# A change to a kernel

A Trainium2 kernel in raw Bass. Each change is traced through the code before it is run; then its result is given, and at the end why.

## The inputs

From the reference program:

~~~python
kernel_name = 'mk_hybrid_d1_jaxref_r8_308b24'
~~~

The reference program's inputs, by name, type and shape:

~~~text
L0_attn_a_x: float32 [4, 1024, 128]
L0_attn_a_w_qkv: float32 [128, 384]
L0_attn_a_w_proj: float32 [128, 128]
L0_attn_b_wq: float32 [128, 128]
L0_attn_b_bq: float32 [128]
L0_attn_b_wk: float32 [128, 128]
L0_attn_b_bk: float32 [128]
L0_attn_b_wv: float32 [128, 128]
L0_attn_b_bv: float32 [128]
L0_attn_b_wo: float32 [128, 128]
L0_attn_b_bo: float32 [128]
L0_attn_b_rot_cos: float32 [512, 4]
L0_attn_b_rot_sin: float32 [512, 4]
L0_ffn_router_w: float32 [8, 128]
L0_ffn_w1_all: float32 [8, 128, 128]
L0_ffn_w2_all: float32 [8, 128, 128]
~~~

## The kernel

This version passes the check below. Parts that the changes do not touch are left out, as marked.

~~~python
from contextlib import ExitStack
import numpy as np
import concourse.bass as bass
from concourse import mybir
F32 = mybir.dt.float32
BF16 = mybir.dt.bfloat16
U32 = mybir.dt.uint32
ALU = mybir.AluOpType
ACT = mybir.ActivationFunctionType
AX = mybir.AxisListType
P = 128
BATCH, T, C = 4, 1024, 128
HEADS = 16
D = C // HEADS
TOKENS = BATCH * T
TILES = TOKENS // P
CHUNK = 512
CT = CHUNK // P
CHUNKS = TOKENS // CHUNK
EXPERTS = 8
EPS = 1e-5
SCALE = float(np.float32(D) ** np.float32(-0.5))
PARTS = 3
PRODUCTS = PARTS * PARTS * D
MROW = 96
KROWS = MROW + PARTS
QUAD = 4
QUADS = HEADS // QUAD
KB = T // P
HT = T // HEADS
VW = D + 1
# ... lines 32 to 37 stand in the diff
def apart(engine, passed):
    engine.sem_inc(passed, 1)
def chunks(engine, steps, ahead=1):
    pairs = (CHUNKS - 1 - ahead) // 2
    steps(0, 0)
    with engine.Fori(0, pairs) as i:
        for k in (1, 2):
            steps(i, k)
    for k in range(2 * pairs + 1, CHUNKS):
        steps(0, k)
def follows(i, k, ahead=1):
    return not isinstance(i, int) or 2 * i + k + ahead < CHUNKS
def tile(X, i, k, u):
    return X[:, bass.ds(i * (2 * CHUNK) + (k * CHUNK + u * C), C)]
def layer_norm(sb, sem, X, xn, normed, transposed, passed, scaled_by_act):
    stats = sb("stats", [P, 2, CT, 6], F32)
    mv = sb("mv", [P, 2, CT, 2], F32)
    std = sb("std", [P, 2, CT], F32)
    rstd = sb("rstd", [P, 2, CT], F32)
    measured = sem("measured")
    merged = sem("merged")
    var_ready = sem("var_ready")
    std_ready = sem("std_ready")
    rstd_ready = sem("rstd_ready")
    centred = sem("centred")
    def take_stats(dve, i, k):
        p = k % 2
        if k >= 2:
            dve.wait_ge(normed, i * (2 * CT) + CT * (k - 1))
        for u in range(CT):
            dve.bn_stats(stats[:, p, u, :], tile(X, i, k, u)).then_inc(measured, 1)
        dve.wait_ge(measured, i * (2 * CT) + CT * (k + 1))
        apart(dve, passed)
        for u in range(CT):
            dve.bn_aggr(mv[:, p, u, :], stats[:, p, u, :]).then_inc(merged, 1)
        dve.wait_ge(merged, i * (2 * CT) + CT * (k + 1))
        dve.tensor_scalar(std[:, p, :], mv[:, p, :, 1], EPS, None, ALU.add).then_inc(var_ready, 1)
    def take_root(act, i, k):
        act.wait_ge(var_ready, i * 2 + (k + 1))
        act.activation(std[:, k % 2, :], std[:, k % 2, :], ACT.Sqrt).then_inc(std_ready, 1)
    def invert(dve, i, k):
        dve.wait_ge(std_ready, i * 2 + (k + 1))
        dve.reciprocal(rstd[:, k % 2, :], std[:, k % 2, :]).then_inc(rstd_ready, 1)
    def centre(pool, i, k):
# ... lines 82 to 85 left out
        x = X[:, bass.ds(i * (2 * CHUNK) + k * CHUNK, CHUNK)].rearrange("p (u c) -> p u c", c=C)
# ... lines 87 to 101 left out
STORES = 16 * 2 * PARTS
def load_quad(sp, Q, K, qk_parts, loaded, causal, b, q):
    for i in range(PARTS):
        for s, buf in enumerate((Q[q], K[q])):
            for j in range(PARTS):
                part = i if s == 0 else j
                row = (PARTS * i + j) * D
                if causal:
                    src = qk_parts[s][part].rearrange("(g d) t -> d g t", d=D)[
                        :, QUAD * q:QUAD * (q + 1), bass.ds(b * T, T)]
                else:
                    src = qk_parts[s][part].rearrange("h (d g) t -> d h (g t)", d=D)[
                        :, bass.ds(b * HEADS + QUAD * q, QUAD), :]
                dst = buf[row:row + D, :].rearrange("p (j t) -> p j t", t=T)
                sp.dma_start(dst, src).then_inc(loaded[q], 16)
def project(nc, outer, name, X, W, V, qk_parts, parts, stored, ident, early, arrivals={}, load_inputs=None,
            before=None, weights_ready=None, after=None):
# ... lines 119 to 122 left out
    with ExitStack() as ctx:
        def sb(n, shape, dt):
            return ctx.enter_context(nc.sbuf_tensor(f"{name}_{n}", shape, dt))
        def psum(n, shape, dt=F32):
            return ctx.enter_context(nc.psum_tensor(f"{name}_{n}", shape, dt))
        def sem(n):
            return outer.enter_context(nc.semaphore(f"{name}_{n}"))
# ... lines 130 to 139 left out
        passed = sem("passed")
        take_stats, take_root, invert, centre, scale = layer_norm(
            sb, sem, X, xn, normed, transposed, passed, True)
# ... lines 143 to 154 left out
        def _(sp):
            if load_inputs is not None:
                load_inputs(sp)
            for p in range(2):
                sp.sem_inc(stored[p], 16)
            def steps(i, k):
                p = k % 2
                sp.wait_ge(part3, i * 4 + (2 * k + 2 + 4))
                for s in range(2):
                    for r in range(PARTS):
# ... lines 165 to 171 left out
                        sp.dma_start(dst, src).then_inc(stored[p], 16)
                if isinstance(i, int) and k == CHUNKS - 3:
                    for c in range(2):
                        sp.wait_ge(stored[c], STORES + 16)
                    early(sp)
            chunks(sp, steps, 2)
        @block.gpsimd
        def _(pool):
# ... lines 180 to 188 left out
            def steps(i, k):
# ... lines 190 to 199 left out
            chunks(pool, steps, 2)
            third_parts(0, CHUNKS - 1)
        @block.scalar
        def _(act):
# ... lines 204 to 217 left out
            def steps(i, k):
# ... lines 219 to 235 left out
            chunks(act, steps, 2)
            second_parts(0, CHUNKS - 1)
        @block.vector
        def _(dve):
# ... lines 240 to 256 left out
            if before is not None:
                before(dve)
            stats_of(0, 1)
            invert(dve, 0, 1)
            def steps(i, k):
# ... lines 262 to 266 left out
                for s in range(2):
# ... lines 268 to 270 left out
                    if rope:
                        half = slice(p * CHUNK, (p + 1) * CHUNK)
                        for w, (to, table) in enumerate(((full, W["cos"]), (turned, W["sin"]))):
# ... lines 274 to 289 left out
            chunks(dve, steps, 2)
            rests(0, CHUNKS - 1)
            if after is not None:
                after(dve)
        @block.tensor
        def _(pe):
            pe.sem_inc(v_ready, 2)
            def transpose(i, k):
                pe.wait_ge(normed, i * (2 * CT) + (CT * k + CT))
                if k:
                    pe.wait_ge(xT_ready, i * 2 + k)
                for u in range(CT):
                    last = pe.transpose(psT[:, flat(u)], xn[:, k % 2, flat(u)], ident)
                last.then_inc(transposed, 1)
            transpose(0, 0)
            if weights_ready is not None:
                pe.wait_ge(*weights_ready)
            def steps(i, k):
                p = k % 2
                pe.wait_ge(xT_ready, i * 2 + (k + 1))
                for w, side in enumerate(sides):
# ... lines 311 to 328 left out
            chunks(pe, steps)
def feed_forward(nc, outer, name, X, W, ident, out_dma):
    with ExitStack() as ctx:
        def sb(n, shape, dt):
            return ctx.enter_context(nc.sbuf_tensor(f"{name}_{n}", shape, dt))
        def psum(n, shape, dt=F32):
            return ctx.enter_context(nc.psum_tensor(f"{name}_{n}", shape, dt))
        def sem(n):
            return outer.enter_context(nc.semaphore(f"{name}_{n}"))
# ... lines 338 to 348 left out
        at = sb("at", [P, CT, 2], F32)
# ... lines 350 to 361 left out
        passed = sem("passed")
        take_stats, take_root, invert, centre, scale = layer_norm(
            sb, sem, X, xn, normed, transposed, passed, False)
# ... lines 365 to 377 left out
        if out_dma is not None:
            @block.sync
            def _(sp):
                def steps(i, k):
                    sp.wait_ge(added, i * (2 * E * CT) + ((k + 1) * E * CT + CT * YS))
                    out_dma(sp, i, k, out_stored)
                chunks(sp, steps)
                sp.wait_ge(out_stored, 32 * CHUNKS)
        @block.gpsimd
        def _(pool):
            centre(pool, 0, 0)
            scale(pool, 0, 0)
            def steps(i, k):
# ... lines 391 to 393 left out
            chunks(pool, steps)
        @block.scalar
        def _(act):
# ... lines 397 to 411 left out
            def steps(i, k):
# ... lines 413 to 425 left out
            chunks(act, steps)
            square(0, E * CHUNKS - 1)
        @block.vector
        def _(dve):
# ... lines 430 to 432 left out
            def find_top(i, k):
# ... lines 434 to 438 left out
                apart(dve, passed)
# ... lines 440 to 446 left out
                dve.tensor_copy(at[:, :, :], top_at[:, :, 0:2]).then_inc(gate_step, 1)
                dve.wait_ge(gate_step, base + 10)
                for c in range(2):
                    dve.tensor_tensor(chosen[:, c, :, :], W["iota"], wide(at[:, :, c]),
                                      ALU.is_equal).then_inc(gate_step, 1)
            def weigh(i, k):
# ... lines 453 to 470 left out
            weigh(0, 0)
            def steps(i, k):
                if follows(i, k):
                    take_stats(dve, i, k + 1)
                if k > 0:
                    weigh(i, k)
                for e in range(E):
# ... lines 478 to 480 left out
                    for u in range(CT):
                        x = tile(X, i, k, u)
# ... lines 483 to 488 left out
            chunks(dve, steps)
        @block.tensor
        def _(pe):
            pe.sem_inc(y_ready, HS)
            def transpose(i, k):
                pe.wait_ge(normed, i * (2 * CT) + (CT * k + CT))
                for u in range(CT):
                    last = pe.transpose(psT[:, flat(u)], xn[:, k % 2, flat(u)], ident)
                last.then_inc(transposed, 1)
            def route(i, k):
                pe.wait_ge(xT_ready, i * 2 + (k + 1))
                for u in range(CT):
                    mm = pe.matmul(psR[:, u * E:(u + 1) * E], xT[:, k % 2, flat(u)], W["router"],
                                   start=True, stop=True)
                mm.then_inc(routed, 1)
            def outputs(i, n):
                pe.wait_ge(hidden_ready, i * (2 * E) + (n + 1 + 2))
                pe.wait_ge(added, i * (2 * E * CT) + (n * CT + CT))
                for u in range(CT):
                    mm = pe.matmul(psY[:, n % YS, flat(u)], hidden[:, n % HS, flat(u)], W["w2"][:, n % E, :],
                                   start=True, stop=True)
                mm.then_inc(y_ready, 1)
            transpose(0, 0)
            route(0, 0)
            def steps(i, k):
                for e in range(E):
                    n = E * k + e
                    pe.wait_ge(relued, i * (2 * E) + (n + 1))
                    pe.matmul(psH[:, n % PH, :], W["w1"][:, e, :], xT[:, k % 2, :], start=True, stop=True
                              ).then_inc(h_ready, 1)
                    if n >= LAG:
                        outputs(i, n - LAG)
                    if e == XT_AT and follows(i, k):
                        transpose(i, k + 1)
                    if e == ROUTE_AT and follows(i, k):
                        route(i, k + 1)
            chunks(pe, steps)
            for n in range(E * CHUNKS - LAG, E * CHUNKS):
                outputs(0, n)
USES = ("max", "turn_max", "turn_out", "turn_batch", "project")
def uses(steps):
    return sum(s[0] in USES for s in steps)
def max_units(causal):
    units = []
    for qt in range(KB):
        keys = P * (qt + 1) if causal else T
        for half in range(-(-keys // CHUNK)):
            n = min(CHUNK, keys - CHUNK * half)
            heads = min(QUAD, CHUNK // n) if n != 3 * P else 1
# ... lines 538 to 569 stand in the diff
                steps.append(("turn_batch", (s - 8) // 2))
            if project and s in (13, 15):
                steps.append(("project", (s - 13) // 2))
            if s == first_half + 9:
                steps.append(("turn_out", 0, 0))
# ... lines 575 to 587 stand in the diff
        self.start = {r: sum(uses(plans[x]) for x in plans if x < r) for r in plans}
    def ready(self, b, r, use):
        return b * self.per_round + (self.base + self.start[r] + use)
    def slot(self, r, use):
        return (self.start[r] + use) % MAX_SLOTS
    def freed(self, b, r, use):
        at = self.start[r] + use
        if at >= MAX_SLOTS:
            return b * self.per_round + (self.base + at + 1 - MAX_SLOTS)
        return b * self.per_round + self.base if self.base else None
def attend(nc, outer, name, causal, X, V, Q, K, qk_parts, stored, loaded, w_out, bias_out, ident, ident_bf, mask, x_dram, max_dram):
    with ExitStack() as ctx:
        def sb(n, shape, dt):
            return ctx.enter_context(nc.sbuf_tensor(f"{name}_{n}", shape, dt))
        def psum(n, shape, dt=F32):
            return ctx.enter_context(nc.psum_tensor(f"{name}_{n}", shape, dt))
        def sem(n):
            return outer.enter_context(nc.semaphore(f"{name}_{n}"))
# ... lines 606 to 615 stand in the diff
        out_nT = sb("out_nT", [P, 2, CHUNK], F32)
        psA = psum("psA", [P, MAX_SLOTS, CHUNK])
        psB = psum("psB", [P, SCORE_SLOTS, CHUNK])
        psO = psum("psO", [P, CHUNK])
        NLOAD = 2 * PARTS * PARTS
        set_up = sem("set_up")
        values_ready = sem("values_ready")
        a_ready = sem("a_ready")
        a_free = sem("a_free")
        b_ready = sem("b_ready")
        exp_done = sem("exp_done")
        masked = sem("masked")
        c_done = sem("c_done")
        out_copied = sem("out_copied")
        neg_ready = sem("neg_ready")
        max_step = sem("max_step")
        MAX_STEPS = 4
        rows_stored = sem("rows_stored")
        rows_loaded = sem("rows_loaded")
        inverted = sem("inverted")
        x_stored = sem("x_stored")
        x_loaded = sem("x_loaded")
# ... lines 638 to 652 stand in the diff
        middle = Round(round_plans, uses(first_plan), PER_ROUND)
        end = Round(last_plans, uses(first_plan), PER_ROUND)
        def rounds(engine, quad):
            quad(first, 0, 0)
            with engine.Fori(0, BATCH - 1) as b:
                for r in range(1, QUADS + 1):
                    quad(middle, b, r)
            for r in range(1, QUADS + 1):
                quad(end, BATCH - 1, r)
        def exists(rnd, r, by):
            return rnd is not end or r + by < QUADS
        def batch_quad(b, r):
            return b + r // QUADS, r % QUADS
        def span(buf, rows, j, start, n):
            return buf[0:rows, j * T + start:j * T + start + n]
        def behind(h, kb):
            return max(0, P * kb - CHUNK * h) if causal else 0
        block = ctx.enter_context(nc.Block())
        @block.sync
        def _(sp):
            def load(b, q):
                load_quad(sp, Q, K, qk_parts, loaded, causal, b, q)
            load(0, 1)
            if x_dram is not None:
                sp.dma_start(x_dram.rearrange("(t p) c -> p t c", p=P),
                             X[:, :].rearrange("p (t c) -> p t c", c=C)).then_inc(x_stored, 16)
                sp.wait_ge(x_stored, 16)
                for b in range(BATCH):
                    for g in range(2):
                        sp.dma_start(X[g * HT:(g + 1) * HT, b * KB * C:(b + 1) * KB * C]
                                     .rearrange("p (k c) -> p k c", c=C),
                                     x_order(x_dram, b, g)).then_inc(x_loaded, 16)
            def quad(rnd, b, r):
                if rnd.base:
                    sp.wait_ge(a_ready, rnd.ready(b, r, 0))
                if rnd is first:
                    for p in range(2):
                        sp.wait_ge(stored[p], STORES * (CHUNKS // 2) + 16)
                if exists(rnd, r, 2):
                    load(*batch_quad(b, r + 2))
                use = 0
                for step in rnd.plans[r]:
# ... lines 695 to 705 stand in the diff
        def _(pool):
            def copy_values(b, q):
                if causal:
                    src = V[:, bass.ds(b * P, P), :].rearrange("p (k h) w -> p k h w", h=HEADS)[
                        :, :, QUAD * q:QUAD * (q + 1), :]
                    dst = values[:, q % 2].rearrange("p (k j) w -> p k j w", j=QUAD)
                else:
# ... lines 713 to 732 stand in the diff
                if exists(rnd, r, 1):
                    if rnd.base:
                        pool.wait_ge(c_done, b * (QUADS * G) + (r * G + WEIGHT_GROUPS))
                        apart(pool, passed)
                    copy_values(*batch_quad(b, r + 1))
                unit = 0
                for step in rnd.plans[r]:
                    if step[0] == "scores":
                        if causal and step[2] >= 4 * step[1]:
                            pool.wait_ge(exp_done, b * (QUADS * U) + (r * U + unit + 1 + SCORE_SLOTS))
                            apart(pool, passed)
                            w = weights[:, unit % (QUAD * WEIGHT_GROUPS), 0:P]
# ... lines 745 to 752 stand in the diff
                        x = X[:, bass.ds(i * CHUNK, CHUNK)].rearrange("p (t c) -> p t c", c=C)
                        pool.tensor_tensor(x, x, bias_out.unsqueeze(1).broadcast_to([P, CT, C]), ALU.add
                                           ).then_inc(x_biased, 1)
            rounds(pool, quad)
        @block.scalar
        def _(act):
            act.sem_inc(exp_done, SCORE_SLOTS)
            act.sem_inc(out_copied, 1)
            def copy_out(rnd, b, r, h, back):
                act.wait_ge(c_done, b * (QUADS * G) + ((r - back) * G + (G if h else G_HALF) + WEIGHT_GROUPS))
                if rnd.base:
                    act.wait_ge(a_ready, rnd.ready(b, r, 0))
                act.copy(out_T[:, h, :], psO[:, :]).then_inc(out_copied, 1)
            def quad(rnd, b, r):
                unit = 0
                if rnd is end and r == QUADS:
                    copy_out(rnd, b, r, 1, 1)
                for step in rnd.plans[r]:
                    if step[0] != "scores":
                        continue
                    _, h, kb, j = step
                    n = CHUNK - behind(h, kb)
                    act.wait_ge(b_ready, b * (QUADS * U) + (r * U + unit + 1))
                    if j == 0:
                        act.wait_ge(c_done, b * (QUADS * G) + (r * G + unit // QUAD + 1))
                    act.activation(weights[:, unit % (QUAD * WEIGHT_GROUPS), 0:n],
                                   psB[:, unit % SCORE_SLOTS, 0:n], ACT.Exp, scale=SCALE
                                   ).then_inc(exp_done, 1)
                    if unit == QUAD * (G_HALF + 1):
                        copy_out(rnd, b, r, 0, 0)
                    if unit == 0 and rnd.base:
                        copy_out(rnd, b, r, 1, 1)
                    unit += 1
            rounds(act, quad)
        @block.vector
        def _(dve):
            dve.memset(psO[:, :], 0.0).then_inc(set_up, 1)
            dve.memset(maxima[:, :, :, :], NEG).then_inc(set_up, 1)
            dve.wait_ge(set_up, 2)
            def quad(rnd, b, r):
                use = 0
                for step in rnd.plans[r]:
                    kind = step[0]
                    if kind not in USES:
                        continue
                    bank = psA[:, rnd.slot(r, use), :]
                    use += 1
                    dve.wait_ge(a_ready, rnd.ready(b, r, use))
                    if kind == "max":
                        s = (r + step[1]) % 2
                        j, heads, qt, half, n, _ = units[step[2]]
                        dve.tensor_reduce(
# ... lines 805 to 817 stand in the diff
                        y = bank.rearrange("p (t j w) -> p t j w", t=CT, j=QUAD)
                        dve.reciprocal(inverse[:, h, :, :], y[:, :, :, D]).then_inc(inverted, 1)
                        dve.wait_ge(inverted, b * (2 * QUADS) + (2 * (r - back) + h + 1))
                        dve.tensor_tensor(
                            out_n[:, CT * h:CT * (h + 1), q * QUAD * D:(q + 1) * QUAD * D]
                            .rearrange("p t (j d) -> p t j d", d=D),
                            y[:, :, :, 0:D], inverse[:, h, :, :].unsqueeze(3).broadcast_to([P, CT, QUAD, D]),
                            ALU.mult).then_inc(a_free, 1)
                    elif kind == "turn_batch":
                        dve.tensor_copy(out_nT[:, step[1], :], bank).then_inc(a_free, 1)
                    elif kind == "project":
                        if x_dram is not None:
                            dve.wait_ge(x_biased, TOKENS // CHUNK)
                        x = X[:, bass.ds(b * T + step[1] * CHUNK, CHUNK)]
                        dve.tensor_tensor(x, x, bank, ALU.add).then_inc(a_free, 1)
            rounds(dve, quad)
        @block.tensor
        def _(pe):
            pe.sem_inc(c_done, WEIGHT_GROUPS)
            pe.wait_ge(set_up, 2)
            def quad(rnd, b, r):
                use = unit = group = diag = 0
                turned = {}
                for step in rnd.plans[r]:
                    kind = step[0]
                    if kind in USES:
                        if rnd.freed(b, r, use) is not None:
                            pe.wait_ge(a_free, rnd.freed(b, r, use))
                        bank = psA[:, rnd.slot(r, use), :]
                        use += 1
                    if kind == "max":
                        _, by, k = step
                        q = (r + by) % QUADS
                        if k == 0:
                            pe.wait_ge(loaded[q], b * (16 * NLOAD) + 16 * NLOAD * ((r + by) // QUADS + 1))
                        j, heads, qt, half, n, diagonal = units[k]
                        for jj in range(heads):
                            to = bank[:, jj * n:(jj + 1) * n]
                            mm = pe.matmul(to, span(Q[q], MROW, j + jj, P * qt, P),
                                           span(K[q], MROW, j + jj, CHUNK * half, n), start=True, stop=not diagonal)
                            if diagonal:
# ... lines 859 to 867 stand in the diff
                        pe.wait_ge(out_copied, b * (2 * QUADS) + (2 * (r - back) + h + 2))
                        for u in range(CT):
                            mm = pe.transpose(bank[:, flat(u)], out_T[:, h, flat(u)], ident)
                        mm.then_inc(a_ready, 1)
                        out_use = use
                    elif kind == "turn_batch":
                        if step[1] == 0:
                            pe.wait_ge(a_free, rnd.ready(b, r, out_use))
                        for u in range(CT):
                            mm = pe.transpose(bank[:, flat(u)], out_n[:, CT * step[1] + u, :], ident)
                        mm.then_inc(a_ready, 1)
                        turned[step[1]] = use
                    elif kind == "project":
                        pe.wait_ge(a_free, rnd.ready(b, r, turned[step[1]]))
                        for u in range(CT):
                            mm = pe.matmul(bank[:, flat(u)], out_nT[:, step[1], flat(u)], w_out,
                                           start=True, stop=True)
                        mm.then_inc(a_ready, 1)
# ... lines 886 to 893 stand in the diff
                                  span(Q[q], KROWS, j, CHUNK * h + n0, CHUNK - n0),
                                  start=True, stop=True).then_inc(b_ready, 1)
                        unit += 1
                    elif kind == "weigh":
                        _, h, kb = step
                        n0 = behind(h, kb)
                        pe.wait_ge(exp_done, b * (QUADS * U) + (r * U + QUAD * (group + 1) + SCORE_SLOTS))
                        if causal and kb >= 4 * h:
                            diag += QUAD
                            pe.wait_ge(masked, b * (QUADS * DIAG) + (r * DIAG + diag))
                        if group == 0:
                            pe.wait_ge(values_ready, b * QUADS + (r + 1))
                        if kb == 0:
                            pe.wait_ge(out_copied, b * (2 * QUADS) + (2 * r + h + 1))
                        last_kb = 4 * h + 3 if causal else KB - 1
                        for j in range(QUAD):
                            mm = pe.matmul(psO[32 * j:32 * j + VW, n0:CHUNK],
                                           values[:, r % 2, QUAD * kb + j if causal else KB * j + kb, :],
                                           weights[:, (QUAD * group + j) % (QUAD * WEIGHT_GROUPS), 0:CHUNK - n0],
                                           start=(kb == 0), stop=(kb == last_kb))
                        mm.then_inc(c_done, 1)
                        group += 1
            rounds(pe, quad)
def x_order(dram, b, g):
    return dram.rearrange("(b t k g) c -> b g t k c", b=BATCH, t=HT, k=KB)[b, g]
def layer(nc, x, w_qkv, w_proj, wq_t, bq, wk_t, bk, wv_t, bv, wo_t, bo, rot_cos, rot_sin, router_t, w1, w2,
# ... lines 920 to 926 stand in the diff
            return ctx.enter_context(nc.sbuf_tensor(n, shape, dt))
        def sem(n):
            return ctx.enter_context(nc.semaphore(n))
        X = sb("X", [P, TILES * C])
        V = sb("V", [P, TILES * HEADS, VW])
        ident = sb("ident", [P, P])
        ident_bf = sb("ident_bf", [P, P], BF16)
        mask = sb("mask", [P, P])
        mask_bf = sb("mask_bf", [P, P], BF16)
        wqkv = sb("wqkv", [P, 3 * C])
        turned = sb("turned_w", [P, 2, HEADS, D])
        wproj = sb("wproj", [P, C])
        wb = sb("wb", [P, 4, C])
        bv_sb = sb("bv_sb", [P, CHUNK])
        bo_sb = sb("bo_sb", [P, C])
        cols = sb("cols", [P, 4])
        squares = sb("squares", [P, 2])
        gains = sb("gains", [P, 2])
        router = sb("router", [P, EXPERTS])
        w1_sb = sb("w1_sb", [P, EXPERTS, C])
        w2_sb = sb("w2_sb", [P, EXPERTS, C])
        iota_sb = sb("iota_sb", [P, CT * EXPERTS])
        Q = [sb(f"Q{s}", [P, QUAD * T], BF16) for s in range(QUADS)]
        K = [sb(f"K{s}", [P, QUAD * T], BF16) for s in range(QUADS)]
        cos = sb("cos", [P, T])
        sin = sb("sin", [P, T])
        prepared = sem("prepared")
        x_tiles = x.rearrange("b (t p) c -> p (b t) c", p=P)
        def load_x(first, last):
            return (X[:, first * CHUNK:last * CHUNK].rearrange("p (t c) -> p t c", c=C),
                    x_tiles[:, first * CT:last * CT, :])
        def half(to, of, h):
            return to[:, h * CHUNK:(h + 1) * CHUNK], of[:, h * CHUNK:(h + 1) * CHUNK]
        groups = [("x0_loaded", [load_x(0, 1), (ident[:, :], identity)]),
                  ("first_loaded", [(wqkv[:, :], w_qkv), half(cos, rope_cos, 0), half(sin, rope_sin, 0)]),
                  ("second_loaded", [load_x(1, 2), half(cos, rope_cos, 1), half(sin, rope_sin, 1)]),
                  ("x_loaded", [load_x(2, CHUNKS)]),
                  ("rest_loaded", [
                      (mask[:, :], causal_mask), (cols[:, 0:1], bq), (cols[:, 1:2], bk), (cols[:, 2:3], rot_cos),
                      (cols[:, 3:4], rot_sin), (wproj[:, :], w_proj), (router[:, :], router_t),
                      (w1_sb[:, :, :], w1.rearrange("e c d -> c e d")), (w2_sb[:, :, :], w2.rearrange("e d c -> d e c")),
                      (iota_sb[:, :], iota), (wb[:, 0, :], wq_t), (wb[:, 1, :], wk_t), (wb[:, 2, :], wv_t),
                      (wb[:, 3, :], wo_t), (bv_sb[:, :], bv), (bo_sb[:, :], bo)] + [
                      (buf[PRODUCTS:last, :].bitcast(U32), zeros_ones[0:last - PRODUCTS, :])
                      for bufs, last in ((Q, MROW), (K, KROWS)) for buf in bufs])]
        loaded = [(sem(n), loads) for n, loads in groups]
        arrived = [(signal, 16 * len(loads)) for signal, loads in loaded]
        def load_inputs(sp):
            for signal, loads in loaded:
                for to, of in loads:
                    sp.dma_start(to, of).then_inc(signal, 16)
# ... lines 978 to 985 left out
        def prepare_rest(dve):
            dve.wait_ge(*arrived[4])
            dve.tensor_copy(ident_bf[:, :], ident[:, :]).then_inc(prepared, 1)
# ... lines 989 to 996 left out
        parts = sb("qk_split", [P, 2, 2, PARTS * CHUNK], BF16)
        def signals(name):
            return ([sem(f"{name}_stored{p}") for p in range(2)], [sem(f"{name}_loaded{q}") for q in range(QUADS)])
        def first_loads(qk, loaded, causal):
            def early(sp):
                load_quad(sp, Q, K, qk, loaded, causal, 0, 0)
            return early
        stored_a, loaded_a = signals("a")
        stored_b, loaded_b = signals("b")
        project(nc, ctx, "pa", X, {
# ... lines 1007 to 1011 left out
        attend(nc, ctx, "aa", True, X, V, Q, K, qk_a, stored_a, loaded_a, wproj[:, :], None, ident[:, :],
               ident_bf[:, :], mask_bf[:, :], None, max_dram)
        feed_forward(nc, ctx, "fa", X, experts, ident[:, :], None)
        project(nc, ctx, "pb", X, {
# ... lines 1016 to 1018 left out
        attend(nc, ctx, "ab", False, X, V, Q, K, qk_b, stored_b, loaded_b, wb[:, 3, :], bo_sb[:, :], ident[:, :],
               ident_bf[:, :], mask_bf[:, :], x_dram, max_dram)
        def store(sp, i, k, signal):
            p = k % 2
            for g in range(2):
                rows = out.rearrange("b (t k g) c -> g t b k c", t=HT, k=KB)[g][
                    :, bass.ds(i + k // 2, 1), CT * p:CT * p + CT, :]
                sp.dma_start(rows, X[g * HT:(g + 1) * HT, bass.ds(i * T + k * CHUNK, CHUNK)]
                             .rearrange("p (o k c) -> p o k c", o=1, c=C)).then_inc(signal, 16)
        feed_forward(nc, ctx, "fb", X, experts, ident[:, :], store)
def kernel(**inputs):
# ... lines 1030 to 1043 left out
    arrays = {
# ... lines 1045 to 1065 left out
        "zeros_ones": np.repeat(np.array([0] * (MROW - PRODUCTS) + [0x3F803F80] * PARTS, dtype=np.uint32)[:, None],
# ... lines 1067 to 1071 left out
    args = [nc.dram_tensor(f"in_{n}", v.shape, mybir.dt.from_np(v.dtype), kind="ExternalInput").ap()
            for n, v in arrays.items()]
    out = nc.dram_tensor("out", (BATCH, T, C), F32, kind="ExternalOutput").ap()
# ... lines 1075 to 1077 left out
~~~

## The check

Each version is built for the chip and then run in the instruction-level simulator with its race detector on. The run must end, and the outputs must be finite and agree with the reference within bounds. A version can fail by a data race, a semaphore race, a deadlock, NaN or inf, wrong values, a read of memory that it has not written, or a refusal by the build. The simulator fills memory that was never written with NaN and refuses most reads of bytes that still belong to an earlier tile.

## Change 1, to the kernel above

~~~diff
--- before.py
+++ after.py
@@ -32,6 +32,9 @@
 NEG = -1.0e30
 SCORE_SLOTS = 4
 WEIGHT_GROUPS = 2
+EARLY = {True: 32, False: 8}
+OPENING = {True: 0.0, False: 0.36}
+LEAD = {True: 0.34, False: 0.0}
 MAX_SLOTS = 3
 def flat(n):
     return slice(n * C, (n + 1) * C)
@@ -538,32 +541,62 @@
             for j in range(0, QUAD, heads):
                 units.append((j, heads, qt, half, n, causal and CHUNK * half + n == keys))
     return units
-def quad_steps(causal, previous, project, ahead):
-    lead = 0.34 if causal else 0.22
+def half_ends(causal):
+    units = max_units(causal)
+    return [sum(u[2] < CT for u in units) - 1, len(units) - 1]
+def early_units(causal):
+    return min(half_ends(causal)[0] + 1 + EARLY[causal], len(max_units(causal)))
+def shares(units):
+    at = [0]
+    for u in units:
+        at.append(at[-1] + u[1] * u[4] + 40)
+    return [x / at[-1] for x in at]
+def quad_steps(causal, opening, previous, project, following):
+    lead = LEAD[causal]
     lag = 6 if causal else 4
     groups = [(h, kb) for h in range(2) for kb in range(4 * (h + 1) if causal else KB)]
     first_half = QUAD * sum(h == 0 for h, _ in groups)
+    total = QUAD * len(groups)
     costs = [CHUNK - (max(0, P * kb - CHUNK * h) if causal else 0) for h, kb in groups]
+    done = [sum(costs[s // QUAD] for s in range(n + 1)) / (QUAD * sum(costs)) for n in range(total)]
     units = max_units(causal)
-    at = [0.0]
-    for u in units:
-        at.append(at[-1] + u[1] * u[4] + 40)
-    at = [x / at[-1] for x in at]
-    steps, done, turn_at = [], 0.0, None
-    following = [(1, k, at[k] - lead) for k in range(len(units))] + [(2, k, at[k] + 1 - lead) for k in range(len(units))]
-    following = [f for f in following if f[0] <= ahead and 0 <= f[2] < 1]
+    ends = half_ends(causal)
+    at = shares(units)
+    def step_at(part):
+        return next(s for s in range(total) if done[s] > part + 1e-9)
+    maxima = {s: [] for s in range(total)}
+    turns = {}
+    def put(by, k, part):
+        s = step_at(part)
+        maxima[s].append(("max", by, k))
+        if k in ends:
+            at_step = s + lag
+            if at_step < total:
+                turns[at_step] = ("turn_max", by, ends.index(k))
+    own = 0.0
+    if opening:
+        own = OPENING[causal]
+        first, start = ends[0] + 1, early_units(causal)
+        for k in range(start, len(units)):
+            put(0, k, own * (at[k] - at[first]) / (1 - at[first]))
+    for k in range(len(units)):
+        part = at[k] - lead
+        if part >= 0 and following >= 1:
+            put(1, k, own + (1 - own) * part)
+        if part < 0 and following >= 2:
+            put(2, k, 1 + part)
+        if k in ends:
+            by, s = (1, step_at(1 + part)) if part < 0 else (0, step_at(part))
+            if s + lag >= total and by <= following and (by or not opening):
+                turns[s + lag - total] = ("turn_max", by, ends.index(k))
+    steps = []
     for g, (h, kb) in enumerate(groups):
         for j in range(QUAD):
             s = QUAD * g + j
             steps.append(("scores", h, kb, j))
-            done += costs[g] / (QUAD * sum(costs))
-            while following and following[0][2] < done - 1e-9:
-                by, k, _ = following.pop(0)
-                steps.append(("max", by, k))
-                if by == 1 and k == len(units) - 1:
-                    turn_at = s + lag
-            if s == turn_at:
-                steps.append(("turn_max", 1))
+            steps += maxima[s]
+            if s in turns:
+                steps.append(turns[s])
             if previous and s == 4:
                 steps.append(("turn_out", 1, 1))
             if project and s in (8, 10):
@@ -575,13 +608,17 @@
         if g >= 1:
             steps.append(("weigh",) + groups[g - 1])
     steps.append(("weigh",) + groups[-1])
-    assert not following and (turn_at is None or turn_at < QUAD * len(groups))
     return steps
 def first_steps(causal):
-    steps = [("max", 0, k) for k in range(len(max_units(causal)))]
-    started = {s[2] for s in quad_steps(causal, False, False, 1) if s[0] == "max" and s[1] == 1}
-    early = [("max", 1, k) for k in range(len(max_units(causal))) if k not in started]
-    return steps + early[:4] + [("turn_max", 0)] + early[4:]
+    units = max_units(causal)
+    ends = half_ends(causal)
+    first = ends[0] + 1
+    own = [("max", 0, k) for k in range(early_units(causal))]
+    ahead = [("max", 1, k) for k, part in enumerate(shares(units)[:-1]) if part < LEAD[causal]]
+    steps = own[:first + 4] + [("turn_max", 0, 0)] + own[first + 4:]
+    if ("max", 0, ends[1]) in own:
+        return steps + ahead[:4] + [("turn_max", 0, 1)] + ahead[4:]
+    return steps + ahead
 class Round:
     def __init__(self, plans, base, per_round):
         self.plans, self.base, self.per_round = plans, base, per_round
@@ -606,10 +643,12 @@
         values = sb("values", [P, 2, KB * QUAD, VW], F32)
         weights = sb("weights", [P, QUAD * WEIGHT_GROUPS, CHUNK], F32)
         maxima = sb("maxima", [P, 2, QUAD * KB, 2], F32)
-        neg_max = sb("neg_max", [P, 2, QUAD * KB], F32)
-        max_rest = sb("max_rest", [P, 2, QUAD * KB], F32)
-        max_parts = sb("max_parts", [P, 2, PARTS, QUAD * KB], BF16)
-        max_rows = sb("max_rows", [P, 2, P], BF16)
+        QM = QUAD * CT
+        M = PARTS * QM
+        neg_max = sb("neg_max", [P, 2, 2, QM], F32)
+        max_rest = sb("max_rest", [P, 2, 2, QM], F32)
+        max_parts = sb("max_parts", [P, 2, 2, PARTS, QM], BF16)
+        max_rows = sb("max_rows", [P, 2, 2, P], BF16)
         out_T = sb("out_T", [P, 2, CHUNK], F32)
         inverse = sb("inverse", [P, 2, CT, QUAD], F32)
         out_n = sb("out_n", [P, KB, C], F32)
@@ -638,15 +677,16 @@
         x_biased = sem("x_biased")
         passed = sem("passed")
         units = max_units(causal)
-        groups = [s for s in quad_steps(causal, False, False, 0) if s[0] == "weigh"]
+        ends = half_ends(causal)
+        groups = [s for s in quad_steps(causal, False, False, False, 0) if s[0] == "weigh"]
         G = len(groups)
         U = QUAD * G
         G_HALF = sum(s[1] == 0 for s in groups)
         DIAG = QUAD * KB
         assert U % (QUAD * WEIGHT_GROUPS) == 0 and U % SCORE_SLOTS == 0
-        first_plan = first_steps(causal) + quad_steps(causal, False, False, 2)
-        round_plans = {r: quad_steps(causal, True, r == QUADS, 2) for r in range(1, QUADS + 1)}
-        last_plans = {r: quad_steps(causal, True, False, min(2, QUADS - 1 - r)) for r in range(1, QUADS)}
+        first_plan = first_steps(causal) + quad_steps(causal, True, False, False, 2)
+        round_plans = {r: quad_steps(causal, False, True, r == QUADS, 2) for r in range(1, QUADS + 1)}
+        last_plans = {r: quad_steps(causal, False, True, False, min(2, QUADS - 1 - r)) for r in range(1, QUADS)}
         last_plans[QUADS] = [("turn_out", 1, 1), ("turn_batch", 0), ("turn_batch", 1), ("project", 0), ("project", 1)]
         PER_ROUND = sum(uses(x) for x in round_plans.values())
         first = Round({0: first_plan}, 0, 0)
@@ -695,11 +735,17 @@
                     use += step[0] in USES
                     if step[0] == "turn_max":
                         sp.wait_ge(a_free, rnd.ready(b, r, use))
-                        q = (r + step[1]) % QUADS
-                        sp.dma_start(max_dram[q].rearrange("r q p -> (r q) p"),
-                                     max_rows[0:PARTS * QUAD * KB, q % 2, :]).then_inc(rows_stored, 16)
-                        sp.wait_ge(rows_stored, b * (16 * QUADS) + 16 * (r + step[1] + 1))
-                        sp.dma_start(Q[q][MROW:KROWS, :], max_dram[q].rearrange("r q p -> r (q p)")
+                        _, by, g = step
+                        q = (r + by) % QUADS
+                        n = 2 * (r + by) + g
+                        sp.dma_start(max_dram[q, g].rearrange("r m p -> (r m) p"), max_rows[0:M, q % 2, g, :]
+                                     ).then_inc(rows_stored, 16)
+                        sp.wait_ge(rows_stored, b * (32 * QUADS) + 16 * (n + 1))
+                        apart(sp, passed)
+                        if n:
+                            sp.wait_ge(rows_loaded, b * (32 * QUADS) + 16 * n)
+                        sp.dma_start(Q[q][MROW:KROWS, :].rearrange("r (j g x) -> r g j x", g=2, x=CHUNK)[:, g],
+                                     max_dram[q, g].rearrange("r (j t) p -> r j (t p)", t=CT)
                                      ).then_inc(rows_loaded, 16)
             rounds(sp, quad)
         @block.gpsimd
@@ -713,20 +759,20 @@
                     src = V[:, bass.ds(b * P + q * (QUAD * KB), QUAD * KB), :]
                     dst = values[:, q % 2]
                 pool.tensor_copy(dst, src).then_inc(values_ready, 1)
-            def split_maxima(b, r):
+            def split_maxima(b, r, g):
                 s = r % 2
-                before = MAX_STEPS * r
-                pool.wait_ge(neg_ready, b * QUADS + (r + 1))
+                before = MAX_STEPS * (2 * r + g)
+                pool.wait_ge(neg_ready, b * (2 * QUADS) + (2 * r + g + 1))
                 apart(pool, passed)
-                pool.tensor_copy(max_parts[:, s, 0, :], neg_max[:, s, :]).then_inc(max_step, 1)
-                pool.wait_ge(max_step, b * (MAX_STEPS * QUADS) + (before + 1))
-                pool.tensor_tensor(max_rest[:, s, :], neg_max[:, s, :], max_parts[:, s, 0, :],
+                pool.tensor_copy(max_parts[:, s, g, 0, :], neg_max[:, s, g, :]).then_inc(max_step, 1)
+                pool.wait_ge(max_step, b * (2 * MAX_STEPS * QUADS) + (before + 1))
+                pool.tensor_tensor(max_rest[:, s, g, :], neg_max[:, s, g, :], max_parts[:, s, g, 0, :],
                                    ALU.subtract).then_inc(max_step, 1)
-                pool.wait_ge(max_step, b * (MAX_STEPS * QUADS) + (before + 2))
+                pool.wait_ge(max_step, b * (2 * MAX_STEPS * QUADS) + (before + 2))
                 apart(pool, passed)
-                pool.tensor_copy(max_parts[:, s, 1, :], max_rest[:, s, :]).then_inc(max_step, 1)
-                pool.wait_ge(max_step, b * (MAX_STEPS * QUADS) + (before + 3))
-                pool.tensor_tensor(max_parts[:, s, 2, :], max_rest[:, s, :], max_parts[:, s, 1, :],
+                pool.tensor_copy(max_parts[:, s, g, 1, :], max_rest[:, s, g, :]).then_inc(max_step, 1)
+                pool.wait_ge(max_step, b * (2 * MAX_STEPS * QUADS) + (before + 3))
+                pool.tensor_tensor(max_parts[:, s, g, 2, :], max_rest[:, s, g, :], max_parts[:, s, g, 1, :],
                                    ALU.subtract).then_inc(max_step, 1)
             copy_values(0, 0)
             def quad(rnd, b, r):
@@ -745,8 +791,8 @@
                             pool.affine_select(out=w, in_=w, pattern=[[1, P]], compare_op=ALU.is_ge,
                                                fill=0.0, base=0, channel_multiplier=-1).then_inc(masked, 1)
                         unit += 1
-                    if step[0] == "max" and step[2] == len(units) - 1:
-                        split_maxima(b, r + step[1])
+                    if step[0] == "max" and step[2] in ends:
+                        split_maxima(b, r + step[1], ends.index(step[2]))
                 if rnd is first and x_dram is not None:
                     pool.wait_ge(x_loaded, 16 * 2 * BATCH)
                     with pool.Fori(0, TOKENS // CHUNK) as i:
@@ -805,13 +851,16 @@
                             maxima[:, s].rearrange("p (j t) h -> p j t h", t=KB)[:, j:j + heads, qt, half:half + 1],
                             bank[:, 0:heads * n].rearrange("p (j n) -> p j n", n=n), AX.X, ALU.max
                         ).then_inc(a_free, 1)
-                        if step[2] == len(units) - 1:
+                        if step[2] in ends:
+                            g = ends.index(step[2])
                             dve.wait_ge(a_free, rnd.ready(b, r, use))
-                            dve.tensor_reduce(neg_max[:, s, :], maxima[:, s, :, :], AX.X, ALU.max, negate=True
-                                              ).then_inc(neg_ready, 1)
+                            dve.tensor_reduce(
+                                neg_max[:, s, g, :].rearrange("p (j t) -> p j t", t=CT),
+                                maxima[:, s].rearrange("p (j g t) h -> p g j t h", g=2, t=CT)[:, g],
+                                AX.X, ALU.max, negate=True).then_inc(neg_ready, 1)
                     elif kind == "turn_max":
-                        dve.tensor_copy(max_rows[0:PARTS * QUAD * KB, (r + step[1]) % 2, :],
-                                        bank[0:PARTS * QUAD * KB, 0:P // 2].bitcast(BF16)).then_inc(a_free, 1)
+                        dve.tensor_copy(max_rows[0:M, (r + step[1]) % 2, step[2], :],
+                                        bank[0:M, 0:P // 2].bitcast(BF16)).then_inc(a_free, 1)
                     elif kind == "turn_out":
                         _, h, back = step
                         q = (r - back) % QUADS
@@ -859,9 +908,11 @@
                                 mm = pe.matmul(to[:, n - P:n], ident_bf, mask, start=False, stop=True)
                         mm.then_inc(a_ready, 1)
                     elif kind == "turn_max":
-                        pe.wait_ge(max_step, b * (MAX_STEPS * QUADS) + MAX_STEPS * (r + step[1] + 1))
-                        pe.transpose(bank[:, 0:P // 2].bitcast(BF16)[0:PARTS * QUAD * KB, :],
-                                     max_parts[:, (r + step[1]) % 2].rearrange("p r m -> p (r m)"), ident_bf
+                        _, by, g = step
+                        pe.wait_ge(max_step, b * (2 * MAX_STEPS * QUADS) + MAX_STEPS * (2 * (r + by) + g + 1))
+                        apart(pe, passed)
+                        pe.transpose(bank[:, 0:P // 2].bitcast(BF16)[0:M, :],
+                                     max_parts[:, (r + by) % 2, g].rearrange("p r m -> p (r m)"), ident_bf
                                      ).then_inc(a_ready, 1)
                     elif kind == "turn_out":
                         _, h, back = step
@@ -886,8 +937,8 @@
                     elif kind == "scores":
                         _, h, kb, j = step
                         q = r % QUADS
-                        if unit == 0:
-                            pe.wait_ge(rows_loaded, b * (16 * QUADS) + 16 * (r + 1))
+                        if unit in (0, QUAD * G_HALF):
+                            pe.wait_ge(rows_loaded, b * (32 * QUADS) + 16 * (2 * r + h + 1))
                         n0 = behind(h, kb)
                         pe.wait_ge(exp_done, b * (QUADS * U) + (r * U + unit + 1))
                         pe.matmul(psB[:, unit % SCORE_SLOTS, 0:CHUNK - n0], span(K[q], KROWS, j, P * kb, P),
@@ -920,7 +971,7 @@
           rope_cos, rope_sin, identity, causal_mask, zeros_ones, iota, out):
     qk_a = [nc.dram_tensor(f"{n}_parts_a", (PARTS, C, TOKENS), BF16, kind="Internal").ap() for n in "qk"]
     qk_b = [nc.dram_tensor(f"{n}_parts_b", (PARTS, BATCH * HEADS, C, HT), BF16, kind="Internal").ap() for n in "qk"]
-    max_dram = nc.dram_tensor("max_rows_dram", (QUADS, PARTS, QUAD * KB, P), BF16, kind="Internal").ap()
+    max_dram = nc.dram_tensor("max_rows_dram", (QUADS, 2, PARTS, QUAD * CT, P), BF16, kind="Internal").ap()
     x_dram = nc.dram_tensor("x_dram", (TOKENS, C), F32, kind="Internal").ap()
     with ExitStack() as ctx:
         def sb(n, shape, dt=F32):
~~~

### Trace

1. Hunks, in diff order.
 - Constants `EARLY`, `OPENING`, `LEAD` are added.
 - `quad_steps` and `first_steps` are rewritten. Maxima are split into two query halves g, and `turn_max` becomes (by, g).
 - `neg_max`, `max_rest`, `max_parts`, `max_rows` gain a g dimension, with M = 3*16 = 48 rows per turn.
 - The plan calls are changed.
 - SP stores and loads one half per `turn_max`, counting `rows_stored` and `rows_loaded` 32 per quad.
 - Pool's `split_maxima` takes g, with 8 `max_step` per quad.
 - DVE reduces per half and copies 48 rows.
 - PE transposes a half, and the score wait comes twice per quad.
 - `max_dram` gains a dimension of 2.

2. Shapes. `max_rows[0:M, q % 2, g, :]` is [48,128], and `max_dram[q, g].rearrange("r m p -> (r m) p")` is [48,128]. The load destination `Q[q][MROW:KROWS, :]` viewed as (j g x), at one g, is [3,4,512]. Its source `r (j t) p -> r j (t p)` with t=4 is [3,4,512]. The DVE input `maxima[:, s]` at one g is [P,4,4,2], and the output is [P,4,4]. The transpose writes 48 rows of 128 BF16 from a [128,48] operand, starting at partition 0, with contiguous even runs, as the Trainium skill's PSUM page asks of 2-byte transposes. These agree. SBUF does not grow: two halves of 16 replace 32 columns, and `max_rows` adds 512 bytes.

3. Units by hand, causal. qt0: n=128, heads 4, 1 unit. qt1: 2 units. qt2: n=384, 4 units. qt3: 4 units. That is 11, so `half_ends` starts at 10. qt4: 4+1, qt5: 4+2, qt6: 4+4, qt7: 8, total 38, so ends = [10, 37]. `early_units(True)` = min(11+32, 38) = 38. Non-causal: 8 units per qt, ends = [31, 63], early = 40.

4. Non-causal plan. There are 64 steps and done[s] = (s+1)/64. In a middle round, max (1,k) falls at step k. The turn for k=31 is at 35, and k=63 spills to 67, which the second loop puts at step 3 of the next round as (0,1). In the opening, own units 40..63 fall at steps 5..22 with the turn (0,1) at 26, before the h=1 scores at step 32. Unit (1,31) is at step 42 with its turn at 46, and (1,63) is at 63, carried to the next round. The last round with `following` 0 still places (0,1) at 3, since by 0 <= 0. Every half has one turn here, in order of n.

5. Causal shares. Costs are heads*n+40: 552, 2*552, 4*424, 4*552 sum to 5560 for the first 11. qt4..qt7 add 2760, 3312, 3904, 4416, total 19952. at[10] = 5008/19952 = 0.2510 and at[37] = 19400/19952 = 0.9723. With `LEAD` 0.34 (6783.7), units 0..13 start before it (unit 13 at 6664, unit 14 at 7216). So k=0..13 have part < 0 and are put as by=2, while k=14..37 are put as by=1.

6. Causal steps. There are 12 groups and 48 steps. The cumulative costs are 512, 896, 1152, 1280, 1792, 2304, 2816, 3328, 3840, 4224, 4480, 4608.
 - Unit 37: part 0.6323 gives 2914, in group 7 at 128 per step, so s=28 and the turn is at 34 as `("turn_max", 1, 1)`.
 - Unit 10: part 1-0.0890 = 0.9110 gives 4197.9, in group 9 at 96 per step. Steps 36..39 end at 3936, 4032, 4128, 4224, so s=39. 39+6 = 45 < 48, so `turns[45] = ("turn_max", 2, 0)` in the same round.

7. Does the carry loop also place something for unit 10? It computes by=1, s=39, and tests `s + lag >= total`: 45 >= 48 is false. So nothing is carried. For unit 37: s=28, 34 >= 48 is false. Each middle round r therefore turns (r+1, g=1) and then (r+2, g=0), that is n = 2r+3 and n = 2r+4.

8. Who turns the first quads in the causal attention? `first_steps(True)`: own is units 0..37. `own[:15]`, then `("turn_max", 0, 0)`, then the rest. Unit 37 is in own, so it returns `steps + ahead[:4] + [("turn_max", 0, 1)] + ahead[4:]`. `ahead` is ("max", 1, 0..13), which includes unit 10, the end of quad 1's half 0. The turn list for round 0 is then (0,0), (0,1), from `quad_steps` (1,1) at 34 and (2,0) at 45. The question is where (1,0) comes from. The by=2 form in round r=-1 does not exist, and the carried form was rejected in step 7. Round 1 emits (1,1) and (2,0), meaning quads 2 and 3. No plan emits n = 2.

9. Consequence on the engines. Pool follows the `max` steps: `step[2] in ends` gives split (0,0), (0,1), (1,0), (1,1), so `max_step` reaches 16 and PE's turn (1,1), waiting 4*(2*1+1+1) = 16, passes. DVE copies it. SP at that step has n = 3: it issues its store and then runs `sp.wait_ge(rows_stored, ... 16 * (n + 1))` = 64. Stores issued so far are n=0, 1, 3, giving 48. SP is the only issuer of these stores and is itself blocked, so 48 never becomes 64.

10. Does anything before that block or save it? The scores of round 0 wait `rows_loaded` 16 and 32, and turns (0,0) and (0,1) supply both: n=0 skips the second wait, n=1 waits 16. Round 0 thus reaches step 34. Afterwards PE in round 1 waits `rows_loaded` 16*(2+0+1) = 48 against at most 32. It stops too, with ACT, DVE and Pool behind it. Counts of `a_ready` and `a_free` share the same plans, so those agree.

11. Races before the hang. `max_rows` and `max_parts` are indexed by quad parity and g, and (0,0), (0,1), (1,1) occupy distinct slots. A rewrite by quad 2 comes only later. In `max_dram`, (q,g) are distinct regions, each read after its full `rows_stored` count. In the `Q` rows, g=0 and g=1 columns are disjoint, and the maxima read only rows below 96. The score reads wait for `rows_loaded` of their own half.

12. Weighing. The layout, indexing and non-causal plan hold. The missing `turn_max` (1,0) in the causal opening plan is fixed by arithmetic at build time and met on every schedule in the first attention. The forecast is that SP waits for 64 on `rows_stored` with only 48 ever coming, and the run hangs.

Verdict before the run: it deadlocks (chance of passing: 4 in 100).

### Result

The version deadlocked.

~~~text
DeadlockException: Deadlock detected!
simulate(): machine quiescent with 6 timeline(s) still parked — deadlock:
  Core 0: SP waits for an instruction of its own.
  The program has branches, so an instruction said to be still to come may never run.
  Core 0: SP is stuck at I-982 (EventSemaphore, just before kernel.py:747): aa_rows_stored (Sem148) is 48 and must be >= 64. SP I-986 (DMACopy, kernel.py:741) would add 16, but comes 2 instructions after this wait, on the same engine; 11 more instructions would add to it.
  Core 0: ACT is stuck at I-20487 (FusedRegOps, just before kernel.py:824): aa_b_ready (Sem141) is 48 and must be >= 49. PE I-5634 (Matmult, kernel.py:944) would add 1, but comes 1 instruction after I-20494, where PE is stuck; 335 more instructions would add to it.
  Core 0: DVE is stuck at I-4218 (TensorReduce, kernel.py:850): aa_a_ready (Sem139) is 95 and must be >= 96. PE I-5640 (Matmult, kernel.py:905) would add 1, but comes 3 instructions after I-20494, where PE is stuck; 247 more instructions would add to it.
  Core 0: PE is stuck at I-20494 (FusedRegOps, just before kernel.py:944): aa_rows_loaded (Sem149) is 32 and must be >= 48. SP I-984 (DMACopy, kernel.py:747) would add 16, but comes 1 instruction after I-982, where SP is stuck; 12 more instructions would add to it.
  Core 0: PL is stuck at I-1437 (EventSemaphore, just before kernel.py:791): aa_exp_done (Sem142) is 52 and must be >= 53. ACT I-2714 (Activation, kernel.py:824) would add 1, but comes 1 instruction after I-20487, where ACT is stuck; 335 more instructions would add to it.
~~~

## Trying a fix

Steps 8 and 9 found it. SP's `aa_rows_stored` stands at 48 against 64, and PE's `aa_rows_loaded` at 32 against 48. `first_steps` must supply `("turn_max", 1, 0)` after unit 10 of `ahead`, before `quad_steps` turns (1, 1); elsewhere the order of n would break.

~~~diff
--- before.py
+++ after.py
@@ -616,4 +616,6 @@
     own = [("max", 0, k) for k in range(early_units(causal))]
     ahead = [("max", 1, k) for k, part in enumerate(shares(units)[:-1]) if part < LEAD[causal]]
+    if ("max", 1, ends[0]) in ahead:
+        ahead.append(("turn_max", 1, 0))
     steps = own[:first + 4] + [("turn_max", 0, 0)] + own[first + 4:]
     if ("max", 0, ends[1]) in own:
~~~

The causal opening now turns n = 0, 1, 2, and round 0 continues with 3 and 4, so every `rows_stored` wait is met and round 1 finds 48. The non-causal `ahead` is empty and stays as it was. All engines count the extra use from the same plan, and `base` grows with it. The risk is a fault in later rounds or the second attention that the hang hid; by the counts none shows, so a pass is likely. Chance of passing: 85 in 100.

The patched version passed the check.

The patched version passes the check, in both attentions; it was not run on a chip. The patch cures the fault and gives up no part of the change. The cause is worded too strongly: "`first_steps` must supply" the turn. The opening plan of `quad_steps` could also hold it, at any step before 34, where (1, 1) is turned, and n would stay in order. No run tested that place. Nor would every other place break the order of n: between turn (0, 1) and unit 10 of `ahead` n would be in order, but PE would wait on `max_step` for a split that needs a maximum which PE issues only later.

## Why change 1 failed

The rule comes from the code: SP's cumulative count needs every earlier turn issued, and in order. Before the change each quad had one turn, and an `assert` in `quad_steps` held it inside the round of its last unit. The change removed that guard and left `first_steps` to match the new placements by hand. A chip would hang as well (not run): the Trainium skill's page "Debugging Trainium Hangs" lists unsatisfiable semaphore waits as a cause.

The trace in hindsight. Step 8 decided it, resting on the placement in step 6 and the rejected carry in step 7. The `rows_stored` and `rows_loaded` counts at which steps 9 and 10 stop SP and PE are the ones that the run reported.

One remark beside them does not hold, and another holds on one reading only. Step 2's "SBUF does not grow" is contradicted by its own sentence, since `max_rows` grows by 512 bytes per partition. Step 11's "A rewrite by quad 2 comes only later" is wrong if it means that the machine stops before the rewrite: `aa_b_ready` 48 and `aa_a_ready` 95 show that PE had finished round 0, turn (2, 0) at step 45 included, and DVE, which waits for 96, had made its copy into slot (0, 0). That rewrite is ordered after the n = 0 store by the `rows_loaded` wait of round 0's first scores.

The patched version keeps the lines of step 11's race claims and met no race in the simulator.

To carry over. When a change splits or moves events that a cumulative wait counts, list them for the opening, middle and last plans. Check for each variant (causal and not) that each number is issued exactly once, and that no engine waits for one that it issues only later.
